# Attention phase: causal mask of the row-maximum pass moved onto TensorE, with a two-slot attention output buffer

A Trainium2 kernel in raw Bass, reviewed for correctness before it was run.

## The reference

~~~python
import numpy as np
import jax
import jax.numpy as jnp
def _softmax(x, axis=-1):
    return jax.nn.softmax(x, axis=axis)
def _gelu(x):
    return jax.nn.gelu(x, approximate=True)
def _silu(x):
    return jax.nn.silu(x)
def _sigmoid(x):
    return jax.nn.sigmoid(x)
def _layernorm(x, axis=-1, eps=1e-05):
    m = jnp.mean(x, axis=axis, keepdims=True)
    v = jnp.var(x, axis=axis, keepdims=True)
    return (x - m) / jnp.sqrt(v + eps)
def _scatter_add(tgt, idx, src, axis=0):
    return tgt.at[idx].add(src)
def _segment_sum(src, seg, n):
    return jax.ops.segment_sum(src, seg, n)
kernel_name = 'mk_macaron_d1_jaxref_r4_9c28f5'
def setup_inputs(seed: int=0):
    np.random.seed(seed)
    _w = jnp.asarray
    def _L0_attn_setup():
        import jax, jax.numpy as jnp
        import numpy as np
        E = 256
        HID = 256
        H = 16
        D = HID // H
        ROPE_BASE = 10000.0
        def _rope(t):
            S = t.shape[2]
            inv_freq = 1.0 / ROPE_BASE ** (jnp.arange(0, D, 2, dtype=jnp.float32) / D)
            ang = jnp.arange(S, dtype=jnp.float32)[:, None] * inv_freq[None, :]
            cos, sin = (jnp.cos(ang), jnp.sin(ang))
            t1, t2 = (t[..., 0::2], t[..., 1::2])
            r1 = t1 * cos - t2 * sin
            r2 = t1 * sin + t2 * cos
            return jnp.stack([r1, r2], axis=-1).reshape(t.shape).astype(t.dtype)
        key = jax.random.key(seed)
        ks = jax.random.split(key, 7)
        sc_in = 1.0 / np.sqrt(E)
        sc_hid = 1.0 / np.sqrt(HID)
        return {'x': jax.random.normal(ks[0], (2, 512, E), dtype=jnp.float32), 'Wq': jax.random.normal(ks[1], (HID, E), dtype=jnp.float32) * sc_in, 'Wk': jax.random.normal(ks[2], (HID, E), dtype=jnp.float32) * sc_in, 'Wv': jax.random.normal(ks[3], (HID, E), dtype=jnp.float32) * sc_in, 'bv': jax.random.normal(ks[4], (HID,), dtype=jnp.float32) * sc_in, 'Wo': jax.random.normal(ks[5], (E, HID), dtype=jnp.float32) * sc_hid, 'bo': jax.random.normal(ks[6], (E,), dtype=jnp.float32) * sc_hid}
    _L0_attn_in = _L0_attn_setup()
    def _L0_ffn_setup():
        import jax, jax.numpy as jnp
        import numpy as np
        import math
        BETA = 0.9
        THRESHOLD = 1.0
        NUM_STEPS = 5
        ALPHA = 2.0
        @jax.custom_vjp
        def spike_fn(u):
            return (u > 0).astype(u.dtype)
        def _spike_fwd(u):
            return (spike_fn(u), u)
        def _spike_bwd(u, g):
            s = jnp.pi / 2.0 * ALPHA * u
            return (g * (ALPHA / 2.0) / (1.0 + s * s),)
        spike_fn.defvjp(_spike_fwd, _spike_bwd)
        key = jax.random.key(seed)
        k1, k2, k3 = jax.random.split(key, 3)
        n_embd = 256
        x = jax.random.normal(k1, (4, 512, n_embd), dtype=jnp.float32)
        W_fc = jax.random.normal(k2, (4 * n_embd, n_embd), dtype=jnp.float32) / math.sqrt(n_embd)
        W_proj = jax.random.normal(k3, (n_embd, 4 * n_embd), dtype=jnp.float32) / math.sqrt(4 * n_embd)
        return {'x': x, 'W_fc': W_fc, 'W_proj': W_proj}
    _L0_ffn_in = _L0_ffn_setup()
    _d = {'L0_attn_x': _L0_attn_in['x'], 'L0_attn_Wq': _L0_attn_in['Wq'], 'L0_attn_Wk': _L0_attn_in['Wk'], 'L0_attn_Wv': _L0_attn_in['Wv'], 'L0_attn_bv': _L0_attn_in['bv'], 'L0_attn_Wo': _L0_attn_in['Wo'], 'L0_attn_bo': _L0_attn_in['bo'], 'L0_ffn_W_fc': _L0_ffn_in['W_fc'], 'L0_ffn_W_proj': _L0_ffn_in['W_proj']}
    _x0 = _d['L0_attn_x']
    _d['L0_attn_x'] = jax.random.normal(jax.random.fold_in(jax.random.key(seed), 1), (2, 2048, 256), dtype=_x0.dtype)
    del _x0
    return _d
def reference(L0_attn_x, L0_attn_Wq, L0_attn_Wk, L0_attn_Wv, L0_attn_bv, L0_attn_Wo, L0_attn_bo, L0_ffn_W_fc, L0_ffn_W_proj):
    def _L0_attn_ref(x, Wq, Wk, Wv, bv, Wo, bo):
        import jax, jax.numpy as jnp
        import numpy as np
        E = 256
        HID = 256
        H = 16
        D = HID // H
        ROPE_BASE = 10000.0
        def _rope(t):
            S = t.shape[2]
            inv_freq = 1.0 / ROPE_BASE ** (jnp.arange(0, D, 2, dtype=jnp.float32) / D)
            ang = jnp.arange(S, dtype=jnp.float32)[:, None] * inv_freq[None, :]
            cos, sin = (jnp.cos(ang), jnp.sin(ang))
            t1, t2 = (t[..., 0::2], t[..., 1::2])
            r1 = t1 * cos - t2 * sin
            r2 = t1 * sin + t2 * cos
            return jnp.stack([r1, r2], axis=-1).reshape(t.shape).astype(t.dtype)
        B, S, _ = x.shape
        scale = 1.0 / np.sqrt(D)
        q = jnp.einsum('bse,he->bsh', x, Wq).reshape(B, S, H, D).transpose(0, 2, 1, 3)
        k = jnp.einsum('bse,he->bsh', x, Wk).reshape(B, S, H, D).transpose(0, 2, 1, 3)
        v = (jnp.einsum('bse,he->bsh', x, Wv) + bv).reshape(B, S, H, D).transpose(0, 2, 1, 3)
        q = _rope(q)
        k = _rope(k)
        scores = jnp.einsum('bhsd,bhtd->bhst', q, k) * scale
        causal = jnp.triu(jnp.ones((S, S), dtype=bool), k=1)
        scores = jnp.where(causal, -jnp.inf, scores)
        probs = jax.nn.softmax(scores, axis=-1)
        out = jnp.einsum('bhst,bhtd->bhsd', probs, v)
        out = out.transpose(0, 2, 1, 3).reshape(B, S, HID)
        return jnp.einsum('bsh,eh->bse', out, Wo) + bo
    def _L0_ffn_ref(x, W_fc, W_proj):
        import jax, jax.numpy as jnp
        import numpy as np
        import math
        BETA = 0.9
        THRESHOLD = 1.0
        NUM_STEPS = 5
        ALPHA = 2.0
        @jax.custom_vjp
        def spike_fn(u):
            return (u > 0).astype(u.dtype)
        def _spike_fwd(u):
            return (spike_fn(u), u)
        def _spike_bwd(u, g):
            s = jnp.pi / 2.0 * ALPHA * u
            return (g * (ALPHA / 2.0) / (1.0 + s * s),)
        spike_fn.defvjp(_spike_fwd, _spike_bwd)
        h = jnp.square(jax.nn.relu(jnp.einsum('bsd,fd->bsf', x, W_fc)))
        y = jnp.einsum('bsf,df->bsd', h, W_proj)
        def step(mem, _):
            reset = jax.lax.stop_gradient(spike_fn(mem - THRESHOLD))
            mem_new = BETA * mem + y - reset * THRESHOLD
            spk = spike_fn(mem_new - THRESHOLD)
            return (mem_new, spk)
        mem0 = jnp.zeros_like(y)
        _, spks = jax.lax.scan(step, mem0, None, length=NUM_STEPS)
        return jnp.sum(spks, axis=0) / NUM_STEPS
    x = L0_attn_x
    x = x + 0.5 * _L0_ffn_ref(_layernorm(x, axis=-1), L0_ffn_W_fc, L0_ffn_W_proj)
    x = x + _L0_attn_ref(_layernorm(x, axis=-1), L0_attn_Wq, L0_attn_Wk, L0_attn_Wv, L0_attn_bv, L0_attn_Wo, L0_attn_bo)
    x = x + 0.5 * _L0_ffn_ref(_layernorm(x, axis=-1), L0_ffn_W_fc, L0_ffn_W_proj)
    return x
_drawn_inputs = setup_inputs
def setup_inputs(seed=0):
    import zlib
    import numpy as np
    out = dict(_drawn_inputs(seed))
    spreads = {}
    factors = {}
    for name, (base, spread) in spreads.items():
        noise = np.random.default_rng([zlib.crc32(name.encode()), seed]).standard_normal(out[name].shape)
        drawn = base * np.exp(spread * noise) if base else spread * noise
        out[name] = jnp.asarray(drawn.astype(out[name].dtype))
    for name, factor in factors.items():
        out[name] = (out[name] * factor).astype(out[name].dtype)
    return out
~~~

## The kernel before

This version passed the check below.

Parts that the change does not touch are left out, as marked.

~~~python
import numpy as np
import concourse.bass as bass
from concourse import mybir
from contextlib import ExitStack
F32 = mybir.dt.float32
F32R = mybir.dt.float32r
BF16 = mybir.dt.bfloat16
ALU = mybir.AluOpType
ACT = mybir.ActivationFunctionType
AX = mybir.AxisListType
P = 128
E = 256
EC = E // P
F = 1024
FC = F // P
B = 2
S = 2048
TOK = B * S
CH = 512
T = CH // P
NC = TOK // CH
H = 16
D = 16
G = 4
NG = H // G
EPS = 1e-5
BETA = 0.9
THRESHOLD = 1.0
STEPS = 5
HB = 4
LAG = 3
QS, KS = (0, 0, 1), (0, 1, 0)
NT = len(QS)
KR = NT * D
NEG = -3.0e38
# ... lines 36 to 54 left out
LEVELS = spike_levels()
def ffn_phase(nc, first, src, dst, w, io, shared):
    tag = "a" if first else "c"
    with ExitStack() as ctx:
        def sb(name, shape, dt=F32):
            return ctx.enter_context(nc.sbuf_tensor(f"{name}_{tag}", shape, dt))
        def pb(name, shape, dt=F32):
            return ctx.enter_context(nc.psum_tensor(f"{name}_{tag}", shape, dt))
        def sem(name):
            return ctx.enter_context(nc.semaphore(f"{name}_{tag}"))
        PN = 3 * E if first else E
        up_hi, up_lo, down_hi, down_lo = shared
        proj_hi, proj_lo = sb("proj_hi", [P, EC, PN], F32R), sb("proj_lo", [P, EC, PN], F32R)
        ident = sb("ident", [P, P])
        xin = sb("xin", [P, T, E])
        xn = sb("xn", [P, T, E])
        xT_hi, xT_lo = sb("xT_hi", [P, EC, CH], F32R), sb("xT_lo", [P, EC, CH], F32R)
        mT_hi, mT_lo = sb("mT_hi", [P, EC, CH], F32R), sb("mT_lo", [P, EC, CH], F32R)
        LN = 2 * T if first else T
# ... lines 74 to 96 left out
        names = ["w_in_" + n for n, _, _, _ in split]
        names += ["const_in", "w_hi", "w_lo", "x_in", "res_in", "up_done", "relu_done", "hi_done",
                  "sq_done", "lo_done", "down_done", "y_evac", "spike", "sum_done", "sum_out"]
        names += ["stats", "aggr", "var", "std", "rec", "sq", "err", "fix", "rstd"]
# ... lines 101 to 108 left out
        CONSTS = 16 * (1 if first else 2)
# ... lines 110 to 125 left out
        def _(sp):
# ... lines 127 to 133 left out
            else:
                sp.dma_start(ain[:, :, :], rows(io["attn"], 0)).then_inc(s["a_in"], 16)
                load_weight(0)
                sp.dma_start(xin[:, :, :], rows(src, 0)).then_inc(s["x_in"], 16)
            sp.dma_start(ident[:, :], w["ident"]).then_inc(s["const_in"], 16)
            if not first:
                sp.dma_start(bias[:, :], w["bo"].partition_broadcast(P)).then_inc(s["const_in"], 16)
            if first:
                load_weight(1)
# ... lines 143 to 277 left out
        def _(dve):
# ... lines 279 to 281 left out
            def norm_var(q):
# ... lines 283 to 287 left out
                wait(dve, "aggr", columns_before(q + 1))
                dve.tensor_scalar(ln[:, 0, lo:hi], mv[:, lo:hi, 1], EPS, None, ALU.add).then_inc(s["var"], 1)
            def norm_scale(q):
                lo, hi = columns(q)
# ... lines 292 to 298 left out
                wait(dve, "err", q + 1)
                dve.tensor_scalar(l[:, 5, :], l[:, 4, :], -0.5, 1.5, ALU.mult, ALU.add).then_inc(s["fix"], 1)
                wait(dve, "fix", q + 1)
                dve.tensor_tensor(l[:, 3, :], l[:, 2, :], l[:, 5, :], ALU.mult).then_inc(s["rstd"], 1)
# ... lines 303 to 313 left out
            def spikes(c, k):
# ... lines 315 to 318 left out
                else:
                    wait(dve, "spike", STEPS * c + k)
                    dve.scalar_tensor_tensor(out=count[:, :], in0=y[:, :], scalar=LEVELS[k], in1=count[:, :],
                                             op0=ALU.is_ge, op1=ALU.add).then_inc(s["spike"], 1)
            def sum_(c):
                wait(dve, "spike", STEPS * (c + 1))
                wait(dve, "res_in", 16 * (c + 1))
                wait(dve, "sum_out", 16 * c)
                dve.scalar_tensor_tensor(out=xsum[:, :, :].rearrange("p t e -> p (t e)"), in0=count[:, :],
                                         scalar=0.5 / STEPS, in1=xres[:, :, :].rearrange("p t e -> p (t e)"),
                                         op0=ALU.mult, op1=ALU.add).then_inc(s["sum_done"], 1)
            def attn_sum(c):
                wait(dve, "o_done", c + 1)
                wait(dve, "xb_done", c + 1)
                wait(dve, "x2_out", 16 * c)
                dve.tensor_tensor(x2[:, :, :].rearrange("p t e -> p (t e)"), gps[:, :, :].rearrange("p g n -> p (g n)"),
                                  xb[:, :, :].rearrange("p t e -> p (t e)"), ALU.add).then_inc(s["x2_done"], 1)
                wait(dve, "x2_done", c + 1)
            def turn_pair(c, x):
# ... lines 338 to 423 left out
        def _(pool):
            def rotate(c, x):
# ... lines 426 to 428 left out
                wait(pool, "part_lo", 2 * (c - 1) + x + 1)
                for m, op in enumerate((ALU.subtract, ALU.add)):
                    pool.tensor_tensor(rot[:, x, m, :], turned[:, m, 0, :], turned[:, m, 1, :], op)\
                        .then_inc(s["rot_done"], 1)
# ... lines 433 to 437 left out
            def add_bias(c):
                wait(pool, "x_in", 16 * (c + 1))
                wait(pool, "x2_done", c)
                pool.tensor_tensor(xb[:, :, :], xin[:, :, :], bias[:, :].unsqueeze(1).broadcast_to([P, T, E]), ALU.add)\
                    .then_inc(s["xb_done"], 1)
            wait(pool, "const_in", CONSTS)
            if first:
                wait(pool, "w_lo", 3)
# ... lines 446 to 452 left out
        def _(pe):
# ... lines 454 to 463 left out
            def down(it, f):
# ... lines 465 to 469 left out
                for t in range(T):
                    for i, (wt, h) in enumerate(((down_hi, h_hi), (down_lo, h_hi), (down_hi, h_lo))):
                        last = pe.matmul(yps[:, t, :], h[:, f % HB, t * P:(t + 1) * P], wt[:, f, :],
                                         start=(f == 0 and i == 0 and t % 2 == 0), stop=(f == FC - 1 and i == 2),
                                         skip_group_check=True)
                last.then_inc(s["down_done"], 1)
            def turn(x, done, bank=tps):
                for t in range(T):
                    for c in range(EC):
                        last = pe.transpose(bank[:, c, t * P:(t + 1) * P], x[:, t, c * P:(c + 1) * P], ident[:, :])
                last.then_inc(s[done], 1)
            def project(out, t, c0, c1):
                for i, (wt, x, c) in enumerate([(a, b, c) for c in range(EC) for a, b in
                                                ((proj_hi, mT_hi), (proj_hi, mT_lo), (proj_lo, mT_hi))]):
                    last = pe.matmul(out, x[:, c, t * P:(t + 1) * P], wt[:, c, c0:c1],
                                     start=(i == 0), stop=(i == 3 * EC - 1))
                return last
            def project_pair(c, x):
                if x == 0:
                    wait(pe, "mid_evac", c + 1)
                    wait(pe, "v_evac", c)
                else:
                    wait(pe, "turn_done", 4 * c + 2)
                for ab in range(2):
                    n0 = (2 * x + ab) * P
                    for i, (wt, x_, k) in enumerate([(a, b, k) for k in range(EC) for a, b in
                                                     ((proj_hi, mT_hi), (proj_hi, mT_lo), (proj_lo, mT_hi))]):
                        last = pe.matmul(gps[:, ab, :], wt[:, k, n0:n0 + P], x_[:, k, :],
                                         start=(i == 0), stop=(i == 3 * EC - 1))
                last.then_inc(s["proj_done"], 1)
            def project_v(c):
                wait(pe, "turn_done", 4 * c + 4)
                for t in range(T):
                    last = project(gps[:, t // 2, (t % 2) * E:(t % 2 + 1) * E], t, 2 * E, 3 * E)
                last.then_inc(s["proj_done"], 1)
            def attn_turn(c):
                wait(pe, "a_in", 16 * (c + 1))
                wait(pe, "x2_done", c)
                turn(ain, "a_T", gps)
            def attn_out(c):
                wait(pe, "a_evac", c + 1)
                for t in range(T):
                    last = project(gps[:, t // 2, (t % 2) * E:(t % 2 + 1) * E], t, 0, E)
                last.then_inc(s["o_done"], 1)
            def body(it, has):
                for f in range(FC):
                    if f > 0 and has(0):
                        up(it, f)
                    if not first and f == 1 and has(-1):
                        attn_out(it + 1)
                    k = 0 if f >= LAG else 1
                    if has(k):
                        down(it - k, (f - LAG) % FC)
                    if first and f == 2 and has(3):
                        project_pair(it - 3, 1)
                    if first and f == 4 and has(3):
                        project_v(it - 3)
                    if first and f == 5 and has(2):
                        wait(pe, "mid_norm", it - 1)
                        turn(xm, "mid_T")
                    if first and f == 7 and has(2):
                        project_pair(it - 2, 0)
                    if f == 6 and has(-1):
                        if first and has(2):
                            wait(pe, "mid_evac", it - 1)
                        wait(pe, "pre_norm", it + 2)
                        turn(xn, "pre_T")
                    if f == 0 and has(0):
                        up(it, 0)
                    if not first and f == 5 and has(-2):
                        attn_turn(it + 2)
            wait(pe, "const_in", CONSTS)
            if not first:
                attn_turn(0)
                wait(pe, "w_lo", 1)
                attn_out(0)
                attn_turn(1)
            wait(pe, "pre_norm", 1)
            turn(xn, "pre_T")
            if first:
                wait(pe, "w_lo", 1)
            pipeline(body)
def attention_phase(nc, w, io):
    with ExitStack() as ctx:
        def sb(name, shape, dt=F32):
            return ctx.enter_context(nc.sbuf_tensor(name, shape, dt))
        def pb(name, shape, dt=F32):
            return ctx.enter_context(nc.psum_tensor(name, shape, dt))
        def sem(name):
            return ctx.enter_context(nc.semaphore(name))
        KB = S // P
        NJ = S // CH
        GROUPS = B * NG
        BLOCKS = NJ * (NJ + 1) * T // 2
        PBUF = 4
        MB = 3
        VW = 32
        HR = P // 2
        qT = [sb(f"qT{p}", [P, NJ, G // 2, CH], F32R) for p in range(2)]
        kT = [sb(f"kT{p}", [P, G // 2, S], F32R) for p in range(2)]
        v_in = [sb(f"v_in{p}", [P, KB, G * D]) for p in range(2)]
        v_w = [sb(f"v_w{p}", [P, KB, G, VW]) for p in range(2)]
        probs = sb("probs", [P, PBUF, G, CH])
        ident = sb("ident_b", [P, P])
        bias = sb("bias_b", [P, E])
        mask = sb("mask_b", [P, CH])
        masked = sb("masked", [P, MB, CH])
        maxes = sb("maxes", [P, 2, 2, G // 2, T, NJ])
        negmax = sb("negmax", [P, G * T])
        negparts = sb("negparts", [P, 2, G * T])
        shiftT = sb("shiftT", [2 * G * T, P])
        osum = sb("osum", [P, CH])
        denom = sb("denom", [P, T * G])
        att = sb("att", [P, T, G * D])
        s_ps = [pb(f"s_ps{p}", [P, 2, CH]) for p in range(2)]
        m_ps = pb("m_ps", [P, MB, CH])
        o_ps = pb("o_ps", [P, CH])
        const_in, mask_ok, bias_in, v_ones = (sem(n) for n in ("const_in_b", "mask_ok", "bias_in", "v_ones"))
        ones_ok = [sem(f"ones_ok{p}") for p in range(2)]
        qk_in = [sem(f"qk_in{p}") for p in range(2)]
        vs_in = [sem(f"vs_in{p}") for p in range(2)]
        v_ready, s_done, exp_done, diag_done, pv_done = (sem(n) for n in (
            "v_ready", "s_done", "exp_done", "diag_done", "pv_done"))
        max_done, max_read, neg_step, shift_in = (sem(n) for n in ("max_done", "max_read", "neg_step", "shift_in"))
        o_read, denom_done, att_out = (sem(n) for n in ("o_read", "denom_done", "att_out"))
        def block_no(n, j, b):
            return BLOCKS * n + 2 * j * (j + 1) + b
        def step_no(n, j):
            return NJ * n + j
        UNITS = [(j, t, hp, par, k, CH if k < j else P * (t + 1))
                 for j in range(NJ) for t in range(T) for hp in range(G // 2) for k in range(j + 1) for par in range(2)]
        MAX_FROM, MAX_TO, SUM = -20, 20, 3
        def place_units():
            cost = [u[5] + 110 for u in UNITS]
            room = []
            for s in range(MAX_FROM, MAX_TO):
                j, b = [(j, b) for j in range(NJ) for b in range(T * j + T)][s % BLOCKS]
                room.append(1 + T - max(0, b - T * j))
            slots, done, full, u = {}, 0, 0, 0
            for s, r in zip(range(MAX_FROM, MAX_TO), room):
                full += r * sum(cost) / sum(room)
                slots[s] = []
                while u < len(UNITS) and (done + cost[u] / 2 <= full):
                    slots[s].append(u)
                    done += cost[u]
                    u += 1
            assert u == len(UNITS)
            return slots
        def ring_order():
            unit_slots, order = place_units(), []
            for g in range(MAX_FROM, BLOCKS * GROUPS):
                for n in range(GROUPS):
                    order += [(g, ("unit", n, u)) for u in unit_slots.get(g - BLOCKS * n, [])]
                order += [(g, ("sums", n, j)) for n in range(GROUPS) for j in range(NJ) if block_no(n, j + 1, SUM) == g
                          or j == NJ - 1 and block_no(n + 1, 0, SUM) == g]
            order.append((BLOCKS * GROUPS, ("sums", GROUPS - 1, NJ - 1)))
            for n in range(GROUPS):
                for j in range(NJ):
                    last = max(i for i, (_, e) in enumerate(order) if e[0] == "unit" and e[1] == n and UNITS[e[2]][0] == j)
                    after = [i for i, (_, e) in enumerate(order) if i > last and e[0] == "unit"][:4]
                    at = after[-1] if after else last
                    order.insert(at + 1, (order[at][0], ("shift", n, j)))
            return order
        ORDER = ring_order()
        ITEM = {e: i for i, (_, e) in enumerate(ORDER)}
        ITEMS = {}
        for g, e in ORDER:
            ITEMS.setdefault(g, []).append(e)
        LAST_UNIT = {(e[1], UNITS[e[2]][0]): e for _, e in ORDER if e[0] == "unit"}
        TERMS = [(m, x, par) for m in range(NT) for x in range(2) for par in range(2)]
        LOADS, SHIFTS = 16 * NT * (2 + G) + 32, 16 * 4
        def wait(eng, sem, value):
            if value > 0:
                eng.wait_ge(sem, value)
        def place(n):
            return (n // NG) * S, n % NG
        def steps():
            return [(n, j) for n in range(GROUPS) for j in range(NJ)]
        block = ctx.enter_context(nc.Block())
        @block.sync
        def _(sp):
            def load(n, m, x, par):
                tok, group = place(n)
                p = n % 2
                rows = slice(HR * par + D * m, HR * par + D * (m + 1))
                heads = io["qkT"][(KS if x else QS)[m], x].rearrange("(g hp par d) t -> g par d hp t", g=NG, hp=G // 2, par=2)
                if x:
                    sp.dma_start(kT[p][rows, :, :].bitcast(F32), heads[group, par, :, :, tok:tok + S]).then_inc(qk_in[p], 16)
                else:
                    for hp in range(G // 2):
                        sp.dma_start(qT[p][rows, :, hp, :].bitcast(F32), heads[group, par, :, hp, tok:tok + S]
                                     .rearrange("d (j c) -> d j c", c=CH)).then_inc(qk_in[p], 16)
            def load_rest(n):
                tok, group = place(n)
                p = n % 2
                for par in range(2):
                    r0 = HR * par + KR
                    sp.dma_start(qT[p][r0:r0 + 2, :, :, :].bitcast(F32), qT[p][r0 + 2:r0 + 4, :, :, :].bitcast(F32))\
                      .then_inc(qk_in[p], 16)
                sp.dma_start(v_in[p][:, :, :], io["v"][tok:tok + S, group * G * D:(group + 1) * G * D]
                             .rearrange("(k p) n -> p k n", p=P)).then_inc(vs_in[p], 16)
            def shift(n, j):
                sp.wait_ge(max_read, ITEM["shift", n, j] + 1)
                for a in range(2):
                    for par in range(2):
                        row, c0 = HR * par + KR + a, G * T * a + G * T // 2 * par
                        out = qT[n % 2][row:row + 1, j, :, :].rearrange("o h (t q) -> o (h t) q", t=T)
                        sp.dma_start(out.bitcast(F32), shiftT[c0:c0 + G * T // 2, :]).then_inc(shift_in, 16)
            def store(n, j):
                tok, group = place(n)
                sp.wait_ge(max_read, ITEM["sums", n, j] + 1)
                sp.dma_start(io["attn"][tok + j * CH:tok + (j + 1) * CH, group * G * D:(group + 1) * G * D]
                             .rearrange("(t p) n -> p t n", p=P), att[:, :, :]).then_inc(att_out, 16)
            def moves(g):
                for what, n, j in ITEMS.get(g, []):
                    if what == "shift":
                        shift(n, j)
                    elif what == "sums":
                        store(n, j)
            sp.dma_start(ident[:, :], w["ident"]).then_inc(const_in, 16)
            sp.wait_ge(mask_ok, 1)
            sp.dma_start(mask[:, CH - P:CH], w["mask"]).then_inc(const_in, 16)
            sp.dma_start(bias[:, :], w["bv"].partition_broadcast(P)).then_inc(bias_in, 16)
            sp.wait_ge(ones_ok[0], 4)
            for term in TERMS:
                load(0, *term)
            load_rest(0)
            for g in range(MAX_FROM, 0):
                moves(g)
            sp.wait_ge(ones_ok[1], 4)
            for n in range(GROUPS):
                for x in range(BLOCKS):
                    if n + 1 < GROUPS:
                        if x == 0:
                            wait(sp, s_done, 2 * block_no(n, 0, 0))
                            wait(sp, v_ready, n)
                            load_rest(n + 1)
                        if x < len(TERMS):
                            load(n + 1, *TERMS[x])
                    moves(BLOCKS * n + x)
            moves(BLOCKS * GROUPS)
            sp.wait_ge(att_out, 16 * NJ * GROUPS)
        @block.gpsimd
        def _(pool):
            for par in range(2):
                pool.memset(qT[0][HR * par + HR // 2:HR * (par + 1), :, :, :].bitcast(F32), 0.0).then_inc(ones_ok[0], 1)
            for par in range(2):
                pool.memset(qT[1][HR * par + HR // 2:HR * (par + 1), :, :, :].bitcast(F32), 0.0).then_inc(ones_ok[1], 1)
            for par in range(2):
                pool.memset(kT[1][HR * par + HR // 2:HR * (par + 1), :, :].bitcast(F32), 1.0).then_inc(ones_ok[1], 1)
            pool.wait_ge(ones_ok[1], 4)
            for p in range(2):
                pool.memset(v_w[p][:, :, :, :], 0.0).then_inc(v_ones, 1)
                pool.wait_ge(v_ones, 2 * p + 1)
                pool.memset(v_w[p][:, :, :, D:D + 1], 1.0).then_inc(v_ones, 1)
                pool.wait_ge(v_ones, 2 * p + 2)
            def widen(n):
                _, group = place(n)
                pool.wait_ge(vs_in[n % 2], 16 * (n // 2 + 1))
                pool.tensor_tensor(v_w[n % 2][:, :, :, 0:D],
                                   v_in[n % 2][:, :, :].rearrange("p k (h d) -> p k h d", d=D),
                                   bias[:, group * G * D:(group + 1) * G * D].rearrange("p (h d) -> p h d", d=D).unsqueeze(1)
                                   .broadcast_to([P, KB, G, D]), ALU.add).then_inc(v_ready, 1)
            pool.wait_ge(bias_in, 16)
            widen(0)
            for n, j in steps():
                for a in range(T):
                    b = T * j + a
                    pool.wait_ge(exp_done, 2 * (block_no(n, j, b) + 1))
                    tile = probs[:, b % PBUF, :, P * a:P * (a + 1)]
                    pool.affine_select(out=tile, in_=tile, compare_op=ALU.is_ge, fill=0.0, base=0,
                                       pattern=[[0, G], [1, P]], channel_multiplier=-1).then_inc(diag_done, 1)
                if j == 1 and n + 1 < GROUPS:
                    widen(n + 1)
        @block.scalar
        def _(act):
            def read_sum(n, j):
                act.wait_ge(pv_done, block_no(n, j, T * j + T))
                if (n, j) != (0, 0):
                    act.wait_ge(max_done, ITEM["sums", (NJ * n + j - 1) // NJ, (j - 1) % NJ] + 1)
                act.activation(osum[:, :], o_ps[:, :], ACT.Copy).then_inc(o_read, 1)
            before = None
            for n, j in steps():
                for b in range(T * j + T):
                    off = max(0, b - T * j) * P
                    blk = block_no(n, j, b)
                    wait(act, pv_done, blk - PBUF + 1)
                    for hp in range(2):
                        act.wait_ge(s_done, 2 * blk + hp + 1)
                        act.activation(probs[:, b % PBUF, 2 * hp:2 * hp + 2, off:CH], s_ps[hp][:, :, off:CH], ACT.Exp,
                                       scale=D ** -0.5).then_inc(exp_done, 1)
                    if b == 1 and before:
                        read_sum(*before)
                before = (n, j)
            read_sum(*before)
        @block.vector
        def _(dve):
            def unit(e):
                j, t, hp, par, k, width = UNITS[e[2]]
                i = ITEM[e]
                dve.wait_ge(max_done, i + 1)
                out = maxes[:, j % 2, par, hp, t, k:k + 1]
                if k < j:
                    dve.tensor_reduce(out, m_ps[:, i % MB, 0:width], AX.X, ALU.max).then_inc(max_read, 1)
                else:
                    dve.tensor_tensor_reduce(masked[:, i % MB, 0:width], m_ps[:, i % MB, 0:width], mask[:, CH - width:CH], 1.0, NEG,
                                             ALU.add, ALU.max, out).then_inc(max_read, 1)
            def negate(n, j, k):
                t = step_no(n, j)
                if k == 0:
                    dve.wait_ge(max_read, ITEM[LAST_UNIT[n, j]] + 1)
                    dve.tensor_reduce(negmax[:, :], maxes[:, j % 2, :, :, :, 0:j + 1].rearrange("p a h t k -> p (a h t) k"), AX.X,
                                      ALU.max, negate=True).then_inc(neg_step, 1)
                elif k == 1:
                    dve.wait_ge(neg_step, 3 * t + 1)
                    if t:
                        dve.wait_ge(max_done, ITEM["shift", (t - 1) // NJ, (t - 1) % NJ] + 1)
                    dve.tensor_copy(negparts[:, 0, :].bitcast(F32R), negmax[:, :]).then_inc(neg_step, 1)
                else:
                    dve.wait_ge(neg_step, 3 * t + 2)
                    dve.tensor_tensor(negparts[:, 1, :].bitcast(F32R), negmax[:, :], negparts[:, 0, :], ALU.subtract)\
                       .then_inc(neg_step, 1)
            def shift_out(e):
                i = ITEM[e]
                dve.wait_ge(max_done, i + 1)
                wait(dve, shift_in, SHIFTS * step_no(e[1], e[2]))
                dve.tensor_copy(shiftT[:, :], m_ps[0:2 * G * T, i % MB, 0:P]).then_inc(max_read, 1)
            def normalise(e):
                t, i = step_no(e[1], e[2]), ITEM[e]
                dve.wait_ge(max_done, i + 1)
                if e[1] == GROUPS - 1 and e[2] == NJ - 1:
                    dve.wait_ge(max_read, i)
                sums = m_ps[:, i % MB, :].rearrange("p (g w) -> p g w", w=VW)
                dve.reciprocal(denom[:, :].unsqueeze(2), sums[:, :, D:D + 1]).then_inc(denom_done, 1)
                dve.wait_ge(denom_done, t + 1)
                wait(dve, att_out, 16 * t)
                dve.tensor_tensor(att[:, :, :].rearrange("p t (h d) -> p (t h) d", d=D), sums[:, :, 0:D],
                                  denom[:, :].unsqueeze(2).broadcast_to([P, T * G, D]), ALU.mult)\
                   .then_inc(max_read, 1)
            for par in range(2):
                dve.memset(kT[0][HR * par + HR // 2:HR * (par + 1), :, :].bitcast(F32), 1.0).then_inc(ones_ok[0], 1)
            dve.memset(mask[:, :], 0.0).then_inc(mask_ok, 1)
            dve.wait_ge(const_in, 32)
            pending = []
            for g in range(MAX_FROM, BLOCKS * GROUPS + 1):
                for e in ITEMS.get(g, []):
                    if e[0] == "unit":
                        unit(e)
                        if LAST_UNIT[e[1], UNITS[e[2]][0]] == e:
                            pending += [(e[1], UNITS[e[2]][0], k) for k in range(3)]
                    elif e[0] == "shift":
                        while pending:
                            negate(*pending.pop(0))
                        shift_out(e)
                    else:
                        normalise(e)
                    if pending:
                        negate(*pending.pop(0))
        @block.tensor
        def _(pe):
            def free_bank(i):
                wait(pe, max_read, i - MB + 1)
            def unit(e):
                n = e[1]
                j, t, hp, par, k, width = UNITS[e[2]]
                i = ITEM[e]
                if e[2] == 0:
                    pe.wait_ge(qk_in[n % 2], LOADS * (n // 2 + 1))
                free_bank(i)
                r0 = HR * par
                pe.matmul(m_ps[:, i % MB, 0:width], qT[n % 2][r0:r0 + HR, j, hp, t * P:(t + 1) * P],
                          kT[n % 2][r0:r0 + HR, hp, k * CH:k * CH + width], start=True, stop=True).then_inc(max_done, 1)
            def turn_shift(e):
                i = ITEM[e]
                free_bank(i)
                pe.wait_ge(neg_step, 3 * step_no(e[1], e[2]) + 3)
                pe.transpose(m_ps[0:2 * G * T, i % MB, 0:P], negparts[:, :, :].rearrange("p a c -> p (a c)"), ident[:, :])\
                  .then_inc(max_done, 1)
            def turn_sums(e):
                i = ITEM[e]
                free_bank(i)
                pe.wait_ge(o_read, step_no(e[1], e[2]) + 1)
                for t in range(T):
                    mm = pe.transpose(m_ps[:, i % MB, t * P:(t + 1) * P], osum[:, t * P:(t + 1) * P], ident[:, :])
                mm.then_inc(max_done, 1)
            def scores(n, j, b, hp):
                off = max(0, b - T * j) * P
                if b == 0 and hp == 0:
                    pe.wait_ge(shift_in, SHIFTS * (step_no(n, j) + 1))
                wait(pe, exp_done, 2 * block_no(n, j, b) + hp - 1)
                for par in range(2):
                    r0 = HR * par
                    mm = pe.matmul(s_ps[hp][:, par, off:CH], kT[n % 2][r0:r0 + HR, hp, b * P:(b + 1) * P],
                                   qT[n % 2][r0:r0 + HR, j, hp, off:CH], start=True, stop=True)
                mm.then_inc(s_done, 1)
            def products(n, j, b):
                off = max(0, b - T * j) * P
                blk = block_no(n, j, b)
                if b == 0:
                    wait(pe, o_read, step_no(n, j))
                    if j == 0:
                        pe.wait_ge(v_ready, n + 1)
                if b < T * j:
                    pe.wait_ge(exp_done, 2 * (blk + 1))
                else:
                    pe.wait_ge(diag_done, T * step_no(n, j) + b - T * j + 1)
                for h in range(G):
                    mm = pe.matmul(o_ps[VW * h:VW * (h + 1), off:CH], v_w[n % 2][:, b, h, :],
                                   probs[:, b % PBUF, h, off:CH], start=(b == 0), stop=(b == T * j + T - 1))
                mm.then_inc(pv_done, 1)
            def ring(items):
                for e in items:
                    if e[0] == "unit":
                        unit(e)
                    elif e[0] == "shift":
                        turn_shift(e)
                    else:
                        turn_sums(e)
            pe.wait_ge(const_in, 32)
            for g in range(MAX_FROM, 0):
                ring(ITEMS.get(g, []))
            slots = [(n, j, b) for n, j in steps() for b in range(T * j + T)]
            for g, (n, j, b) in enumerate(slots):
                items = ITEMS.get(g, [])
                units = sum(e[0] == "unit" for e in items)
                q = [units * quarter // 4 for quarter in range(4)]
                ring(items[:q[1]])
                scores(n, j, b, 0)
                ring(items[q[1]:q[2]])
                scores(n, j, b, 1)
                ring(items[q[2]:q[3]])
                if g >= 2:
                    products(*slots[g - 2])
                ring(items[q[3]:])
            for slot in slots[-2:]:
                products(*slot)
            ring(ITEMS[BLOCKS * GROUPS])
def build(nc, x, w, out):
    x1 = nc.dram_tensor("x1", (TOK, E), F32, kind="Internal").ap()
    v = nc.dram_tensor("v_tok", (TOK, E), F32, kind="Internal").ap()
    qkT = nc.dram_tensor("qkT_parts", (2, 2, E, TOK), F32, kind="Internal").ap()
    attn = nc.dram_tensor("attn_tok", (TOK, E), F32, kind="Internal").ap()
    x2 = nc.dram_tensor("x2_tok", (TOK, E), F32, kind="Internal").ap()
    with ExitStack() as ctx:
        shared = [ctx.enter_context(nc.sbuf_tensor(name, shape, F32R)) for name, shape in
                  (("up_hi", [P, EC, F]), ("up_lo", [P, EC, F]), ("down_hi", [P, FC, E]), ("down_lo", [P, FC, E]))]
        ffn_phase(nc, True, x, x1, w, {"v": v, "qkT": qkT}, shared)
        attention_phase(nc, w, {"v": v, "qkT": qkT, "attn": attn})
        ffn_phase(nc, False, x1, out, w, {"attn": attn, "x2": x2}, shared)
def kernel(L0_attn_x, L0_attn_Wq, L0_attn_Wk, L0_attn_Wv, L0_attn_bv, L0_attn_Wo, L0_attn_bo, L0_ffn_W_fc,
           L0_ffn_W_proj):
    import numpy as np
    import concourse.bacc as bacc
    from concourse.bass_utils import run_bass_kernel_spmd
    f32 = np.float32
    inv = (f32(1.0) / f32(10000.0) ** (np.arange(0, D, 2, dtype=f32) / f32(D))).astype(f32)
    angle = np.arange(S, dtype=f32)[:, None] * inv[None, :]
    def table(t):
        return np.tile(t.astype(f32).T, (H, 1))
    def halves(wt):
        m = np.asarray(wt).T.reshape(E, H, D // 2, 2)
        return [m[:, :, :, 0].reshape(E, -1), m[:, :, :, 1].reshape(E, -1)]
    arrays = {
        "x": np.asarray(L0_attn_x).reshape(TOK, E),
        "up": np.asarray(L0_ffn_W_fc).T,
        "down": np.asarray(L0_ffn_W_proj).T,
        "qkv": np.concatenate(halves(L0_attn_Wq) + halves(L0_attn_Wk) + [np.asarray(L0_attn_Wv).T], axis=1),
        "o": np.asarray(L0_attn_Wo).T,
        "bv": np.asarray(L0_attn_bv),
        "bo": np.asarray(L0_attn_bo),
        "rot": np.stack([table(np.cos(angle)), table(np.sin(angle)), table(np.cos(angle))], axis=1),
        "ident": np.eye(P, dtype=f32),
        "mask": np.triu(np.full((P, P), NEG, dtype=f32), k=1),
    }
    arrays = {k: np.ascontiguousarray(a) for k, a in arrays.items()}
    nc = bacc.Bacc("TRN2", target_bir_lowering=False, num_devices=1)
    w = {k: nc.dram_tensor(f"in_{k}", a.shape, F32, kind="ExternalInput").ap() for k, a in arrays.items()}
    out = nc.dram_tensor("out", (TOK, E), F32, kind="ExternalOutput").ap()
    build(nc, w["x"], w, out)
    r = run_bass_kernel_spmd(nc, [{f"in_{k}": a for k, a in arrays.items()}], core_ids=[0])
    return r.results[0]["out"].reshape(B, S, E)
~~~

## The change

The row-maximum pass of the attention phase used VectorE to add the causal mask and reduce in one instruction, through a full-width mask and a scratch tile. The new version adds the mask on TensorE, accumulating an identity-times-mask matmul in bf16 onto the diagonal 128 columns in PSUM, so that VectorE does a plain max reduction for every unit. The freed SBUF holds bf16 copies of the mask and the identity. The normalised output tile `att` gets two slots, so that normalising one step need not wait for the store of the step before.

~~~diff
--- before.py
+++ after.py
@@ -571,17 +571,17 @@
         v_w = [sb(f"v_w{p}", [P, KB, G, VW]) for p in range(2)]
         probs = sb("probs", [P, PBUF, G, CH])
         ident = sb("ident_b", [P, P])
         bias = sb("bias_b", [P, E])
-        mask = sb("mask_b", [P, CH])
-        masked = sb("masked", [P, MB, CH])
+        mask = sb("mask_b", [P, P])
+        maskb, identb = sb("maskb", [P, P], BF16), sb("identb", [P, P], BF16)
         maxes = sb("maxes", [P, 2, 2, G // 2, T, NJ])
         negmax = sb("negmax", [P, G * T])
         negparts = sb("negparts", [P, 2, G * T])
         shiftT = sb("shiftT", [2 * G * T, P])
         osum = sb("osum", [P, CH])
         denom = sb("denom", [P, T * G])
-        att = sb("att", [P, T, G * D])
+        att = sb("att", [P, 2, T, G * D])
         s_ps = [pb(f"s_ps{p}", [P, 2, CH]) for p in range(2)]
         m_ps = pb("m_ps", [P, MB, CH])
         o_ps = pb("o_ps", [P, CH])
         const_in, mask_ok, bias_in, v_ones = (sem(n) for n in ("const_in_b", "mask_ok", "bias_in", "v_ones"))
@@ -678,18 +678,17 @@
             def store(n, j):
                 tok, group = place(n)
                 sp.wait_ge(max_read, ITEM["sums", n, j] + 1)
                 sp.dma_start(io["attn"][tok + j * CH:tok + (j + 1) * CH, group * G * D:(group + 1) * G * D]
-                             .rearrange("(t p) n -> p t n", p=P), att[:, :, :]).then_inc(att_out, 16)
+                             .rearrange("(t p) n -> p t n", p=P), att[:, j % 2, :, :]).then_inc(att_out, 16)
             def moves(g):
                 for what, n, j in ITEMS.get(g, []):
                     if what == "shift":
                         shift(n, j)
                     elif what == "sums":
                         store(n, j)
             sp.dma_start(ident[:, :], w["ident"]).then_inc(const_in, 16)
-            sp.wait_ge(mask_ok, 1)
-            sp.dma_start(mask[:, CH - P:CH], w["mask"]).then_inc(const_in, 16)
+            sp.dma_start(mask[:, :], w["mask"]).then_inc(const_in, 16)
             sp.dma_start(bias[:, :], w["bv"].partition_broadcast(P)).then_inc(bias_in, 16)
             sp.wait_ge(ones_ok[0], 4)
             for term in TERMS:
                 load(0, *term)
@@ -767,14 +766,9 @@
             def unit(e):
                 j, t, hp, par, k, width = UNITS[e[2]]
                 i = ITEM[e]
                 dve.wait_ge(max_done, i + 1)
-                out = maxes[:, j % 2, par, hp, t, k:k + 1]
-                if k < j:
-                    dve.tensor_reduce(out, m_ps[:, i % MB, 0:width], AX.X, ALU.max).then_inc(max_read, 1)
-                else:
-                    dve.tensor_tensor_reduce(masked[:, i % MB, 0:width], m_ps[:, i % MB, 0:width], mask[:, CH - width:CH], 1.0, NEG,
-                                             ALU.add, ALU.max, out).then_inc(max_read, 1)
+                dve.tensor_reduce(maxes[:, j % 2, par, hp, t, k:k + 1], m_ps[:, i % MB, 0:width], AX.X, ALU.max).then_inc(max_read, 1)
             def negate(n, j, k):
                 t = step_no(n, j)
                 if k == 0:
                     dve.wait_ge(max_read, ITEM[LAST_UNIT[n, j]] + 1)
@@ -801,16 +795,17 @@
                     dve.wait_ge(max_read, i)
                 sums = m_ps[:, i % MB, :].rearrange("p (g w) -> p g w", w=VW)
                 dve.reciprocal(denom[:, :].unsqueeze(2), sums[:, :, D:D + 1]).then_inc(denom_done, 1)
                 dve.wait_ge(denom_done, t + 1)
-                wait(dve, att_out, 16 * t)
-                dve.tensor_tensor(att[:, :, :].rearrange("p t (h d) -> p (t h) d", d=D), sums[:, :, 0:D],
+                wait(dve, att_out, 16 * (t - 1))
+                dve.tensor_tensor(att[:, e[2] % 2, :, :].rearrange("p t (h d) -> p (t h) d", d=D), sums[:, :, 0:D],
                                   denom[:, :].unsqueeze(2).broadcast_to([P, T * G, D]), ALU.mult)\
                    .then_inc(max_read, 1)
             for par in range(2):
                 dve.memset(kT[0][HR * par + HR // 2:HR * (par + 1), :, :].bitcast(F32), 1.0).then_inc(ones_ok[0], 1)
-            dve.memset(mask[:, :], 0.0).then_inc(mask_ok, 1)
             dve.wait_ge(const_in, 32)
+            dve.tensor_copy(maskb[:, :], mask[:, :]).then_inc(mask_ok, 1)
+            dve.tensor_copy(identb[:, :], ident[:, :]).then_inc(mask_ok, 1)
             pending = []
             for g in range(MAX_FROM, BLOCKS * GROUPS + 1):
                 for e in ITEMS.get(g, []):
                     if e[0] == "unit":
@@ -836,10 +831,14 @@
                 if e[2] == 0:
                     pe.wait_ge(qk_in[n % 2], LOADS * (n // 2 + 1))
                 free_bank(i)
                 r0 = HR * par
-                pe.matmul(m_ps[:, i % MB, 0:width], qT[n % 2][r0:r0 + HR, j, hp, t * P:(t + 1) * P],
-                          kT[n % 2][r0:r0 + HR, hp, k * CH:k * CH + width], start=True, stop=True).then_inc(max_done, 1)
+                mm = pe.matmul(m_ps[:, i % MB, 0:width], qT[n % 2][r0:r0 + HR, j, hp, t * P:(t + 1) * P],
+                               kT[n % 2][r0:r0 + HR, hp, k * CH:k * CH + width], start=True, stop=True)
+                if k == j:
+                    mm = pe.matmul(m_ps[:, i % MB, t * P:(t + 1) * P], identb[:, :], maskb[:, :],
+                                   start=False, stop=True, skip_group_check=True)
+                mm.then_inc(max_done, 1)
             def turn_shift(e):
                 i = ITEM[e]
                 free_bank(i)
                 pe.wait_ge(neg_step, 3 * step_no(e[1], e[2]) + 3)
@@ -884,9 +883,9 @@
                     elif e[0] == "shift":
                         turn_shift(e)
                     else:
                         turn_sums(e)
-            pe.wait_ge(const_in, 32)
+            pe.wait_ge(mask_ok, 2)
             for g in range(MAX_FROM, 0):
                 ring(ITEMS.get(g, []))
             slots = [(n, j, b) for n, j in steps() for b in range(T * j + T)]
             for g, (n, j, b) in enumerate(slots):
~~~

## The check

The check is the build for the chip, then a run in the instruction-level simulator with its race detector on. The run must end, and the outputs must be finite and agree with the reference within bounds. The ways it can end:

A. it passes
B. a data race: two accesses to the same memory (SBUF, PSUM or DRAM) that nothing orders, a PSUM bank conflict among them
C. a semaphore race: a wait that different increments can meet, or an increment or clear that is not ordered with a wait and can change what the wait sees
D. deadlock or hang: instructions wait on each other for ever, whether the build finds the cycle, the simulator stops, or the run times out
E. NaN or inf turns up in an output or on the way
F. wrong values: finite, but they differ from the reference by more than the check allows
G. a read of memory that was never written or still holds another tile's data, or an access out of bounds
H. the build refuses the kernel: no space, an operand or instruction that the hardware rules do not allow, or a check of the builder such as low-precision accumulation
I. the chip stops the program with an error

## The review, before the run

**Mask arithmetic.** `identb.T @ maskb` gives `maskb[q, k]`, which is `NEG` for k > q. For `k == j` the unit's width is `P * (t + 1)`, so columns `t*P:(t+1)*P` are the diagonal block, the same columns the old `mask[:, CH - width:CH]` covered. -3.0e38 fits in bf16, the off-diagonal products are zeros, and score plus -3.0e38 stays finite in fp32. Safe.

**Accumulation in `m_ps`.** The first matmul has `start=True` and sets the written bits of columns 0:width on all 128 partitions. The second has `start=False` and lands inside those columns, so it adds. `skip_group_check=True` covers the reopened group, as `down` already does. Both run in order on TensorE, and only the second carries `max_done`, so each item still counts one. `free_bank(i)` still guards the bank. A 64-row matmul followed by a 128-row one in the same bank is new, but the two share rows and issue in order. Small doubt.

**Constants.** `ident` and `mask` are both counted on `const_in`, and VectorE waits for the full 32. It then makes the two copies, each adding 1 to `mask_ok`. TensorE waits `mask_ok >= 2`, which also covers its use of fp32 `ident` through VectorE's wait. SP no longer waits on `mask_ok`, and nothing waits in a circle.

**Space and shapes.** `masked` (6 KiB per partition) goes and `mask` shrinks by 1.5 KiB. `att` grows by 1 KiB and the bf16 tiles add 512 bytes. PSUM stays at 4 + 3 + 1 banks. Both matmul operands are bf16.

**`max_read`.** Every unit still adds exactly one, from the single `tensor_reduce`, so the `ITEM` numbering holds.

**`att` and `att_out`: the place that deserves the least trust.** The slot is `j % 2`, equal to `t % 2` because NJ = 4. Step t overwrites the slot that store t-2 reads. The guard is `wait(dve, att_out, 16 * (t - 1))`, meant to say that stores 0 to t-2 have finished.

All stores increment the single `att_out`. Before the change, normalise t waited for `16 * t`, and store t was issued only after that normalise (`sp.wait_ge(max_read, ITEM["sums", n, j] + 1)`). At most one store was therefore in flight, and the count had only one meaning.

Now take t = 0, 1, 2:
- Normalise 0 and 1 skip the wait, since the values are -16 and 0.
- Store 0 follows the sums item at slot 7, and store 1 the one at slot 15. Between them SP waits only on `max_read` and other semaphores that do not depend on store 0's completion.
- At slot 27, normalise 2 waits for `att_out >= 16` with both stores issued, so up to 32 increments can arrive.

Each store covers 128 partitions, so by the Trainium skill's DMA: Bandwidth & Descriptors page it runs on 16 engines, each adding one when its own share lands. That page also says completion is not FIFO per issuing engine. Unless another wait already shows store 0 complete, fifteen increments from store 0 plus one from store 1 meet the wait while store 0 is still reading slot 0, which normalise 2 then overwrites. The same holds for every later t up to 31 at which no other wait has already shown the earlier store complete.

In simulated time the stores are probably long finished, so values would come out right. A detector that judges by ordering sees a wait that two unordered DMAs can satisfy. Elsewhere this phase avoids that shape: `qk_in` and `vs_in` have one semaphore per slot. `shift_in` waits for complete sets, and the next set is issued only after the previous one has been waited for.

The repair is one `att_out` per slot, with normalise t waiting `16 * (t // 2)` on slot `t % 2`. The store increments its slot's semaphore and the final SP wait takes 256 on each.

**Deadlock.** The wait was only loosened, and the final wait `16 * NJ * GROUPS` still matches 32 stores.

Chances: A 0.22, B 0.07, C 0.62, D 0.01, E 0.01, F 0.02, G 0.01, H 0.03, I 0.01.

Forecast: C

## The result

The version failed with a semaphore race.

~~~text
SemaphoreRace: DVE (I-6754) waits for semaphore $167 att_out >= 32, which can be met by SP (I-3830) (incremented it to 32) and also by SP (I-3842) (incremented it to 48): on hardware the wait may pass after either.
~~~

## The repair

A later version passed the same check. Against the failing version:

~~~diff
--- before.py
+++ after.py
@@ -585,19 +585,20 @@
         m_ps = pb("m_ps", [P, MB, CH])
         o_ps = pb("o_ps", [P, CH])
         const_in, mask_ok, bias_in, v_ones = (sem(n) for n in ("const_in_b", "mask_ok", "bias_in", "v_ones"))
         ones_ok = [sem(f"ones_ok{p}") for p in range(2)]
         qk_in = [sem(f"qk_in{p}") for p in range(2)]
         vs_in = [sem(f"vs_in{p}") for p in range(2)]
         v_ready, s_done, exp_done, diag_done, pv_done = (sem(n) for n in (
             "v_ready", "s_done", "exp_done", "diag_done", "pv_done"))
         max_done, max_read, neg_step, shift_in = (sem(n) for n in ("max_done", "max_read", "neg_step", "shift_in"))
-        o_read, denom_done, att_out = (sem(n) for n in ("o_read", "denom_done", "att_out"))
+        o_read, denom_done = sem("o_read"), sem("denom_done")
+        att_out = [sem(f"att_out{p}") for p in range(2)]
         def block_no(n, j, b):
             return BLOCKS * n + 2 * j * (j + 1) + b
         def step_no(n, j):
             return NJ * n + j
         UNITS = [(j, t, hp, par, k, CH if k < j else P * (t + 1))
                  for j in range(NJ) for t in range(T) for hp in range(G // 2) for k in range(j + 1) for par in range(2)]
         MAX_FROM, MAX_TO, SUM = -20, 20, 3
         def place_units():
             cost = [u[5] + 110 for u in UNITS]
@@ -673,19 +674,19 @@
                 for a in range(2):
                     for par in range(2):
                         row, c0 = HR * par + KR + a, G * T * a + G * T // 2 * par
                         out = qT[n % 2][row:row + 1, j, :, :].rearrange("o h (t q) -> o (h t) q", t=T)
                         sp.dma_start(out.bitcast(F32), shiftT[c0:c0 + G * T // 2, :]).then_inc(shift_in, 16)
             def store(n, j):
                 tok, group = place(n)
                 sp.wait_ge(max_read, ITEM["sums", n, j] + 1)
                 sp.dma_start(io["attn"][tok + j * CH:tok + (j + 1) * CH, group * G * D:(group + 1) * G * D]
-                             .rearrange("(t p) n -> p t n", p=P), att[:, j % 2, :, :]).then_inc(att_out, 16)
+                             .rearrange("(t p) n -> p t n", p=P), att[:, j % 2, :, :]).then_inc(att_out[j % 2], 16)
             def moves(g):
                 for what, n, j in ITEMS.get(g, []):
                     if what == "shift":
                         shift(n, j)
                     elif what == "sums":
                         store(n, j)
             sp.dma_start(ident[:, :], w["ident"]).then_inc(const_in, 16)
             sp.dma_start(mask[:, :], w["mask"]).then_inc(const_in, 16)
             sp.dma_start(bias[:, :], w["bv"].partition_broadcast(P)).then_inc(bias_in, 16)
@@ -701,19 +702,20 @@
                     if n + 1 < GROUPS:
                         if x == 0:
                             wait(sp, s_done, 2 * block_no(n, 0, 0))
                             wait(sp, v_ready, n)
                             load_rest(n + 1)
                         if x < len(TERMS):
                             load(n + 1, *TERMS[x])
                     moves(BLOCKS * n + x)
             moves(BLOCKS * GROUPS)
-            sp.wait_ge(att_out, 16 * NJ * GROUPS)
+            for p in range(2):
+                sp.wait_ge(att_out[p], 16 * NJ * GROUPS // 2)
         @block.gpsimd
         def _(pool):
             for par in range(2):
                 pool.memset(qT[0][HR * par + HR // 2:HR * (par + 1), :, :, :].bitcast(F32), 0.0).then_inc(ones_ok[0], 1)
             for par in range(2):
                 pool.memset(qT[1][HR * par + HR // 2:HR * (par + 1), :, :, :].bitcast(F32), 0.0).then_inc(ones_ok[1], 1)
             for par in range(2):
                 pool.memset(kT[1][HR * par + HR // 2:HR * (par + 1), :, :].bitcast(F32), 1.0).then_inc(ones_ok[1], 1)
             pool.wait_ge(ones_ok[1], 4)
@@ -790,19 +792,19 @@
                 dve.tensor_copy(shiftT[:, :], m_ps[0:2 * G * T, i % MB, 0:P]).then_inc(max_read, 1)
             def normalise(e):
                 t, i = step_no(e[1], e[2]), ITEM[e]
                 dve.wait_ge(max_done, i + 1)
                 if e[1] == GROUPS - 1 and e[2] == NJ - 1:
                     dve.wait_ge(max_read, i)
                 sums = m_ps[:, i % MB, :].rearrange("p (g w) -> p g w", w=VW)
                 dve.reciprocal(denom[:, :].unsqueeze(2), sums[:, :, D:D + 1]).then_inc(denom_done, 1)
                 dve.wait_ge(denom_done, t + 1)
-                wait(dve, att_out, 16 * (t - 1))
+                wait(dve, att_out[t % 2], 16 * (t // 2))
                 dve.tensor_tensor(att[:, e[2] % 2, :, :].rearrange("p t (h d) -> p (t h) d", d=D), sums[:, :, 0:D],
                                   denom[:, :].unsqueeze(2).broadcast_to([P, T * G, D]), ALU.mult)\
                    .then_inc(max_read, 1)
             for par in range(2):
                 dve.memset(kT[0][HR * par + HR // 2:HR * (par + 1), :, :].bitcast(F32), 1.0).then_inc(ones_ok[0], 1)
             dve.wait_ge(const_in, 32)
             dve.tensor_copy(maskb[:, :], mask[:, :]).then_inc(mask_ok, 1)
             dve.tensor_copy(identb[:, :], ident[:, :]).then_inc(mask_ok, 1)
             pending = []
~~~

## Why

The fault is the combination of two lines in the change. The output tile became two-slotted, `att = sb("att", [P, 2, T, G * D])`, and the guard in `normalise` was loosened from `wait(dve, att_out, 16 * t)` to `wait(dve, att_out, 16 * (t - 1))`. Every store, of either slot, still added 16 to the one semaphore `att_out`.

Count the message out. Here t = `step_no(n, j)` = NJ * n + j, with NJ = 4. Store t is the (t + 1)-th increment, so it brings the count to 16 * (t + 1). A wait for 32 means 16 * (t - 1) = 32, so t = 3 (n = 0, j = 3). The increment to 32 is store 1 and the increment to 48 is store 2.

The wait at t = 3 protects slot 1, which store 1 reads, so it means "store 1 has finished". It can also be reached once store 2 has been issued, because nothing makes store 2 wait for store 1's completion. `store` waits only on `max_read`, which `normalise` raises. Normalise 2 had waited only for `att_out >= 16`, which stands for store 0. So store 1 and store 2 may be in flight together before the wait, and either one's increments may carry the count to 32. That is the message.

Before the change the count had one meaning. Normalise t waited for `16 * t`, and store t was issued only after normalise t had raised `max_read`. No second store was ever in flight.

The repair gives each slot its own semaphore:
- `att_out = [sem(f"att_out{p}") for p in range(2)]` creates the pair.
- The store does `.then_inc(att_out[j % 2], 16)`.
- Normalise does `wait(dve, att_out[t % 2], 16 * (t // 2))`.

The parities agree because NJ is even. At t = 3 the wait is `att_out[1] >= 16`. Only store 1 has touched that semaphore, because store 3 is issued after normalise 3. In general store t follows normalise t, which has waited for store t - 2, so each semaphore has at most one store in flight.

This is a cure: the wait now proves that the last reader of the slot has finished, and the two-slot overlap is kept. The final wait becomes 16 * 4 * 8 // 2 = 256 on each semaphore, matching 16 stores per slot. That line only follows from the split. Putting `o_read` and `denom_done` on a line of their own has no effect on the fault.

The repair leaves the mask matmul, the bf16 copies and the `mask_ok` waits as they were. The repaired version passed, so those parts were not what failed. Going back to `wait(dve, att_out, 16 * t)` should also remove the ambiguity, at the price of the overlap (not run).

The evidence does not settle why the tool names t = 3. By the printed lines stores 0 and 1 have both been issued at the wait at t = 2 (`att_out >= 16`) too.

## On a chip

It could do harm on a chip: the Trainium skill's page DMA: Bandwidth & Descriptors says that with two DMAs in flight on one semaphore, the later one's early engine completions can fill the count before the earlier one has finished. Normalise would then overwrite a slot of `att` that a store is still reading, and wrong rows could reach `attn`. Stores are at least four blocks apart in the code, so the overlap may be rare; no chip run is shown.

## The review in hindsight

The forecast was right. The deciding step was to ask how many stores can be in flight when the wait is reached: "At most one store was therefore in flight, and the count had only one meaning" for the old code, against "with both stores issued, so up to 32 increments can arrive" for the new. The proposed repair is the one that was made, down to `16 * (t // 2)` and 256 on each final wait.

The review worked its example at t = 2, while the tool reported t = 3. Its sentence "The same holds for every later t up to 31" covers the reported trip. The mask, accumulation and space checks, in which it found no fault (with a small doubt left on accumulation), agree with the repaired version passing with those lines unchanged.

## What to carry to other kernels

When a buffer that DMAs read or fill goes from one slot to two and a wait is relaxed by one step, count how many DMAs on that semaphore can be in flight when the wait is reached. If it is more than one, and the threshold lies above what is already known to have landed and below the count once all of them have landed, the threshold no longer names a particular DMA, even though the totals still match. Give each slot its own semaphore, as the repair did here, count again how many DMAs can be in flight on each, and recompute every wait on it, the final drain included.
